# A change to a kernel

A Trainium2 kernel in raw Bass. Each change is traced through the code before it is run; then its result is given, and at the end why.

## The inputs

From the reference program:

~~~python
kernel_name = 'mk_vit_tower_d1_tok_img1024_r4_b172aa'
~~~

The reference program's inputs, by name, type and shape:

~~~text
x: float32 [8, 256, 256, 1]
L0_tok_Wa: float32 [1024, 1]
L0_tok_ba: float32 [1]
L0_tok_Wd1: float32 [3072, 3]
L0_tok_bd1: float32 [3]
L0_tok_Wd2: float32 [12288, 3]
L0_tok_bd2: float32 [3]
L0_tok_Wd3: float32 [49152, 3]
L0_tok_bd3: float32 [3]
L0_attn_A: float32 [64]
L0_attn_Wb: float32 [256, 64]
L0_attn_bb: float32 [64]
L0_attn_Wc: float32 [64, 256]
L0_attn_bc: float32 [256]
L0_attn_Wd: float32 [256, 256]
L0_attn_bd: float32 [256]
L0_attn_Wdelta: float32 [256, 64]
L0_attn_bdelta: float32 [64]
L0_ffn_clip_x: float32 [1]
L0_ffn_clip_down: float32 [1]
L0_ffn_w_gate: float32 [704, 256]
L0_ffn_w_up: float32 [704, 256]
L0_ffn_w_down: float32 [256, 704]
~~~

## The kernel

This version passes the check below. Parts that the changes do not touch are left out, as marked.

~~~python
from contextlib import ExitStack
import concourse.bass as bass
from concourse import mybir
def build_tower(nc, x, dot_weights, mixer_weights, channel_params, row_params, gate_rows, up_rows, down_rows, out):
    fp32, bf16, i16 = mybir.dt.float32, mybir.dt.bfloat16, mybir.dt.int16
    ALU, ACT, AX = mybir.AluOpType, mybir.ActivationFunctionType, mybir.AxisListType
    ABSMAX = bass.bass_isa.ReduceOp.absmax
    P = 128
    IMAGES, T, C, _ = x.shape
    HALVES = 2
    B = IMAGES // HALVES
    S = P // B
    R = T // S
    CH = C // P
    HID = P // 2
    INTER = down_rows.shape[2] - HID
    NT = INTER // P
    REST = INTER - NT * P
    TILES = NT + 1
    BLK = 512
    NBLK = HALVES * P * R // BLK
    TPB = BLK // P
    PAIR = B // 2 * T
    QMAX = 127.0
    EPS = 1e-5
    NW = 10
    A_, V_, H_, D_ = range(4)
    REF_ORDER = (H_, V_, D_)
    with ExitStack() as ctx:
        def sb(name, shape, dt=fp32):
            return ctx.enter_context(nc.sbuf_tensor(name, shape, dt))
        def sem(name):
            return ctx.enter_context(nc.semaphore(name))
# ... lines 34 to 36 left out
            def take(self, shape, dt=fp32, size=4):
                n = 1
                for k in shape[1:]:
                    n *= k
                words = n * size // 4
                v = self.tensor[0:shape[0], self.at:self.at + words]
                self.at += words
                assert self.at <= self.floats
                if dt != fp32:
                    v = v.bitcast(dt)
                names = "abcde"[:len(shape) - 1]
                sizes = dict(zip(names, shape[1:]))
                return v.rearrange(f"p ({' '.join(names)}) -> p {' '.join(names)}", **sizes) if len(names) > 1 else v
            def clear(self):
                self.at = 0
        early = Arena("early", R * C // 4 + R * C // 16 + 2 * HALVES * R * C + 2 * (R * C + R * C // 4 + R * C // 16))
        raw = Arena("raw", 3 * TILES * C * 3 // 2)
        middle = Arena("middle", 5 * HALVES * (R * C // 4 + R * C // 16 + R * C // 64))
        state_mem = Arena("state_mem", (7 * HALVES + 4 + 2 * HALVES) * PAIR)
# ... lines 56 to 129 left out
        wscale = sb("wscale", [P, 3, TILES])
# ... lines 131 to 134 left out
        wg_q = wg_f[:, 0:TILES // 2, :].rearrange("p t c -> p (t c)").bitcast(bf16).rearrange("p (t c) -> p t c", t=TILES)
        wu_q = wu_f[:, 0:TILES // 2, :].rearrange("p t c -> p (t c)").bitcast(bf16).rearrange("p (t c) -> p t c", t=TILES)
        wdn_q = wdn_f[:, 0:CH // 2, :].rearrange("p a i -> p (a i)").bitcast(bf16).rearrange("p (a i) -> p a i", a=CH)
        wqT = sb("wqT", [P, 36, P], bf16)
        diag = sb("diag", [P, CH, P])
        dn_row = sb("dn_row", [P, C])
        out_row = sb("out_row", [P, C])
# ... lines 142 to 145 left out
        xscale = sb("xscale", [P, 1])
        xinv = sb("xinv", [P, 1])
        gscale = sb("gscale", [P, 2, TILES])
        state_mem.clear()
        xq_i = state_mem.take([P, HALVES, R, C], i16, 2)
# ... lines 151 to 157 stand in the diff
        amax = sb("amax", [P, NU // 2])
        amaxg = sb("amaxg", [P, NU // 2])
        amax1 = sb("amax1", [P, 1])
        ascale = sb("ascale", [P, 1])
# ... lines 162 to 170 stand in the diff
        bank = [ctx.enter_context(nc.psum_tensor(f"bank{n}", [P, 512], fp32)) for n in range(8)]
# ... lines 172 to 177 stand in the diff
        gate_in, up_in, down_in = sem("gate_in"), sem("up_in"), sem("down_in")
        consts, pool_seq = sem("consts"), sem("pool_seq")
        ident_ready = sem("ident_ready")
        dve_seq, act_seq = sem("dve_seq"), sem("act_seq")
        bands = [sem(f"bands{n}") for n in range(HALVES)]
        bT_psum = [sem(f"bT_psum{n}") for n in range(HALVES)]
        bT_ready = [sem(f"bT_ready{n}") for n in range(HALVES)]
        dots_done, part_ready, logits_done = sem("dots_done"), sem("part_ready"), sem("logits_done")
        z_ready, ez_ready, wts_ready, v_ready = sem("z_ready"), sem("ez_ready"), sem("wts_ready"), sem("v_ready")
        var_ready, rstd_ready, nmr_ready = sem("var_ready"), sem("rstd_ready"), sem("nmr_ready")
        xn_ready, xn_late_ready, xnT_psum, xnT_ready = sem("xn_ready"), sem("xn_late_ready"), sem("xnT_psum"), sem("xnT_ready")
        proj_done, relu_ready, sp_ready = sem("proj_done"), sem("relu_ready"), sem("sp_ready")
        bbar_ready = sem("bbar_ready")
        alog_ready, edn_ready, eup_ready, hT_ready = sem("alog_ready"), sem("edn_ready"), sem("eup_ready"), sem("hT_ready")
        mix_done, mix_added, bias3_ready = sem("mix_done"), sem("mix_added"), sem("bias3_ready")
        acol_a, acol_b, acol_ready = sem("acol_a"), sem("acol_b"), sem("acol_ready")
        winv_ready, wi_ready, wq_ready = sem("winv_ready"), sem("wi_ready"), sem("wq_ready")
        wqT_psum, wqT_ready = sem("wqT_psum"), sem("wqT_ready")
        diag_ready, dn_psum = sem("diag_ready"), sem("dn_psum")
        clip_e = sem("clip_e")
        xmax_ready, gmax_ready, xinv_ready = sem("xmax_ready"), sem("gmax_ready"), sem("xinv_ready")
        xqi_ready, gscale_ready = sem("xqi_ready"), sem("gscale_ready")
# ... lines 200 to 208 stand in the diff
            def mark(self, instruction):
                self.n += 1
                instruction.then_inc(self.semaphore, 1)
                return self.n
            def wait(self, n):
                self.engine.wait_ge(self.semaphore, n)
            def link(self, instruction):
                self.wait(self.mark(instruction))
        units = []
        for k in range(NBLK):
            units += [(t, k, None) for t in range(NT)]
            if k % 2:
                units.append((NT, k - 1, k))
        unit_of = {}
        for u, (t, k0, k1) in enumerate(units):
            unit_of[t, k0] = u
            if k1 is not None:
                unit_of[t, k1] = u
        UNITS_BY_BLOCK = [sum(1 for _, k0, k1 in units if max(k0, k1 or 0) <= k) for k in range(NBLK)]
        QUANT_ORDER, BLOCK_DONE = [], {}
        for k in range(NBLK):
# ... lines 230 to 237 stand in the diff
            xv = x.rearrange("(h b) (s r) c o -> h (b s) r (c o)", h=HALVES, s=S)
            sp_eng.dma_start(xt[:, 0, 0:R // 2, :], xv[0][:, 0:R // 2, :]).then_inc(x_in[0], 16)
            sp_eng.dma_start(xt[:, 0, R // 2:R, :], xv[0][:, R // 2:R, :]).then_inc(x_in[1], 16)
            sp_eng.dma_start(wT[:, :], dot_weights).then_inc(wT_in, 16)
            sp_eng.dma_start(xt[:, 1, :, :], xv[1]).then_inc(x_in[2], 16)
            sp_eng.dma_start(rows_in[:, :], row_params).then_inc(rows_sem, 16)
            sp_eng.dma_start(cols[:, :], channel_params).then_inc(col_in, 16)
            sp_eng.dma_start(wg_f[:, :, :], gate_rows).then_inc(gate_in, 16)
            sp_eng.dma_start(wu_f[:, :, :], up_rows).then_inc(up_in, 16)
            sp_eng.dma_start(wdn_f[:, :, :], down_rows).then_inc(down_in, 16)
# ... lines 248 to 257 stand in the diff
        def _(pool):
            seq = Steps(pool, pool_seq)
            seq.mark(nc.gpsimd.memset(ident[:, :], 0.0))
            seq.link(nc.gpsimd.memset(ones[:, :], 1.0))
            nc.gpsimd.affine_select(out=ident[:, :], in_=ident[:, :], compare_op=ALU.not_equal, fill=1.0, base=0,
# ... lines 263 to 269 left out
            for level, (lo, hi) in enumerate(((0, 3), (3, 6), (6, NW))):
                for b in range(B):
                    step = seq.mark(nc.gpsimd.affine_select(
                        out=strip_mask[:, lo:hi, :], in_=strip_mask[:, lo:hi, :], compare_op=ALU.not_equal,
                        fill=0.5 ** (level + 1), base=-S * b, pattern=[[0, hi - lo], [-1, S]], channel_multiplier=1))
                    seq.wait(step)
# ... lines 276 to 297 left out
            for k in range(3):
                seq.link(nc.gpsimd.tensor_scalar(bsel[:, k, :], bpart[:, k, :], row_of3[:, k:k + 1], None, ALU.mult))
            seq.link(nc.gpsimd.tensor_tensor(bsel[:, 0, :], bsel[:, 0, :], bsel[:, 1, :], ALU.add))
            nc.gpsimd.tensor_tensor(bias3[:, :], bsel[:, 0, :], bsel[:, 2, :], ALU.add).then_inc(bias3_ready, 1)
            def inverse_std(n):
                norm, half = divmod(n, HALVES)
                pool.wait_ge(var_ready, n + 1)
                nc.gpsimd.tensor_tensor(rstd[:, norm, half, :], var[:, norm, half, :], minus_half[:, :],
                                        ALU.pow).then_inc(rstd_ready, 1)
            for n in range(2 * HALVES):
# ... lines 308 to 318 stand in the diff
        @block.tensor
        def _(pe):
            def transpose(dst, src, eye):
                return nc.tensor.transpose(dst, src, eye)
            pe.wait_ge(ident_ready, 1)
            def bands_transposed(half):
# ... lines 325 to 327 left out
                for n, piece in enumerate(pieces):
# ... lines 329 to 334 left out
                    last = transpose(own(half, n // 4)[:, (n % 4) * P:(n % 4 + 1) * P], piece, ident[:, :])
                    if n % 4 == 3:
                        last.then_inc(bT_psum[half], 1)
# ... lines 338 to 359 left out
            def ffn_weights_transposed():
                for n in range(36):
                    kind, t, c = n // 12, n // 2 % 6, n % 2
                    if n % 12 == 0:
                        pe.wait_ge(wq_ready, kind + 1)
                    if n == 0:
                        pe.wait_ge(mix_added, R // 2)
                    if n == 32:
                        pe.wait_ge(wqT_ready, 1)
# ... lines 369 to 372 left out
                    dst = own(0, n // 8 % 4)[:, :].bitcast(bf16)[:, (n % 8) * P:(n % 8 + 1) * P]
                    last = transpose(dst, src, ident16[:, :])
                    if n % 8 == 7 or n == 35:
                        last.then_inc(wqT_psum, 1)
                pe.wait_ge(diag_ready, 1)
                pe.wait_ge(wqT_ready, 2)
                for c in range(CH):
                    last = nc.tensor.matmul(own(0, 1)[:, c * P:(c + 1) * P], ones[:, :], diag[:, c, :],
                                            start=True, stop=True)
                last.then_inc(dn_psum, 1)
            def xn_transposed(half):
                for g in range(2):
                    for c in range(CH):
                        for i in range(4):
                            r = 4 * g + i
                            pe.wait_ge(xn_ready, half * R + r + 1)
                            last = transpose(own(half, 2 * g + c)[:, i * P:(i + 1) * P],
                                             xn[:, half, r, c * P:(c + 1) * P], ident[:, :])
                        last.then_inc(xnT_psum, 1)
            def projections(half):
# ... lines 393 to 395 left out
                for k, w in enumerate((wdel_t, wb_t)):
                    for pair in range(2):
                        for c in range(CH):
                            last = nc.tensor.matmul(own(half, k)[pair * HID:(pair + 1) * HID, :], w[:, c, :],
                                                    xnT[:, half, c, pair * PAIR:(pair + 1) * PAIR],
                                                    start=(c == 0), stop=(c == CH - 1))
                    last.then_inc(proj_done, 1)
            MIX = [2, 3, 0, 1]
            def mix_direct(half, banks):
                for n in banks:
                    if n == 2:
                        pe.wait_ge(relu_ready, half + 1)
                    if n == 3:
                        pe.wait_ge(bbar_ready, half + 1)
                    for i in range(2):
                        for c in range(CH):
# ... lines 412 to 423 stand in the diff
                        last = nc.tensor.matmul(dst, hv[:, 2 * n + i::R], wc_t[:, :], start=False, stop=True,
                                                skip_group_check=True)
# ... lines 426 to 446 stand in the diff
                            w = wqT[:, 12 * kind + 2 * t + c, :]
                            if k1 is None:
                                last = nc.tensor.matmul(dst[:, :], w, xqT[:, k, c, :], start=(c == 0), stop=(c == CH - 1))
                            else:
# ... lines 451 to 468 stand in the diff
            bands_transposed(1)
            dots(1)
# ... lines 471 to 491 stand in the diff
            seq = Steps(sc, act_seq)
            def coefficients():
                sc.wait_ge(col_in, 16)
                seq.mark(nc.scalar.activation(acol[:, 3:4], cols[:, 0:1], ACT.Relu))
                seq.link(nc.scalar.activation(acol[:, 0:1], cols[:, 0:1], ACT.Abs))
                seq.link(nc.scalar.activation(acol[:, 1:2], acol[:, 0:1], ACT.Exp, scale=-1.0))
                nc.scalar.activation(sig[:, 0, :], cols[:, 3:5], ACT.Exp, scale=-1.0).then_inc(clip_e, 1)
                nc.scalar.activation(acol[:, 2:3], acol[:, 1:2], ACT.Ln, bias=1.0).then_inc(acol_a, 1)
            def bands_out(half, groups):
                for g in groups:
                    sc.wait_ge(bT_psum[half], g + 1)
                    nc.scalar.activation(bandT[:, half, 4 * g:4 * g + 4, :].rearrange("p n q -> p (n q)"),
                                         own(half, g)[:, :], ACT.Copy).then_inc(bT_ready[half], 1)
            def softmax_exp(half):
                sc.wait_ge(z_ready, half + 1)
                nc.scalar.activation(ez[:, half, :], zc[:, half, :], ACT.Exp).then_inc(ez_ready, 1)
            def scale_vertical(half):
                sc.wait_ge(wts_ready, half + 1)
                for n in (2, 1, 0):
                    nc.scalar.activation(vband[n][:, half, :], band[n][:, half, V_, :], ACT.Copy,
                                         scale=wts[:, half, 3 * n + 1:3 * n + 2]).then_inc(v_ready, 1)
            def quantise_weights(kind):
                if kind == 0:
                    sc.wait_ge(winv_ready, 1)
                if kind < 2:
                    for t in range(TILES):
                        last = nc.scalar.activation((wg_i, wu_i)[kind][:, t, :], (wg_f, wu_f)[kind][:, t, :], ACT.Copy,
                                                    scale=winv[:, kind, t:t + 1])
                else:
# ... lines 521 to 534 stand in the diff
                    nc.scalar.activation(xn[:, half, r, :], h[:, half, r, :], ACT.Identity,
                                         bias=nmr[:, norm, half, r:r + 1],
                                         scale=rstd[:, norm, half, r:r + 1]).then_inc(xn_ready, 1)
            def xn_out(half):
                for g in range(2):
                    for c in range(CH):
                        k = 2 * g + c
                        sc.wait_ge(xnT_psum, 4 * half + k + 1)
                        dst = xnT[:, half, c, :].rearrange("p (q r) -> p r q", r=R)[:, 4 * g:4 * g + 4, :]
                        nc.scalar.activation(dst, own(half, k)[:, :].rearrange("p (r q) -> p r q", r=4),
                                             ACT.Copy).then_inc(xnT_ready, 1)
            def softplus(half):
                sc.wait_ge(proj_done, 2 * half + 1)
                step = seq.mark(nc.scalar.activation(za[:, half, :], own(half, 0)[:, :], ACT.Abs, bias=cols[:, 2:3]))
                nc.scalar.activation(relu[:, half, :], own(half, 0)[:, :], ACT.Relu, bias=cols[:, 2:3]).then_inc(relu_ready, 1)
                seq.wait(step)
                seq.link(nc.scalar.activation(za[:, half, :], za[:, half, :], ACT.Exp, scale=-1.0))
                nc.scalar.activation(sp[:, half, :], za[:, half, :], ACT.Ln, bias=1.0).then_inc(sp_ready, 1)
            def decays(half):
                sc.wait_ge(alog_ready, half + 1)
                v = lambda t: t[:, half, :].rearrange("p (a t) -> p a t", t=T)
                nc.scalar.activation(v(edn)[:, :, 1:T], v(alog)[:, :, 0:T - 1], ACT.Exp, scale=-1.0).then_inc(edn_ready, 1)
                nc.scalar.activation(eup[:, half, :], alog[:, half, :], ACT.Exp).then_inc(eup_ready, 1)
            nc.scalar.preload_act_table_set("natural_log_exp_and_others")
# ... lines 559 to 564 left out
            softmax_exp(1)
            scale_vertical(1)
            normalise(0, 0, range(R))
            xn_out(0)
            softplus(0)
# ... lines 570 to 605 stand in the diff
                    nc.scalar.activation(act_i[:, u, :], act[:, u, :], ACT.Copy, scale=ainv[:, :]).then_inc(acti_ready, 1)
        @block.vector
        def _(dve):
            seq = Steps(dve, dve_seq)
            tt, ts, stt = nc.vector.tensor_tensor, nc.vector.tensor_scalar, nc.vector.scalar_tensor_tensor
            def analyse_level(n, half):
                rows, width = R >> n, C >> (n + 1)
                lh = lohi[n]
                if n == 0:
                    src = xt[:, half, :, :]
                    for q in range(2 if half == 0 else 1):
                        dve.wait_ge(x_in[q if half == 0 else 2], 16)
                        rr = slice(q * R // 2, (q + 1) * R // 2) if half == 0 else slice(0, R)
                        tt(lh[:, 0, rr, :], src[:, rr, 0::2], src[:, rr, 1::2], ALU.add)
                        step = seq.mark(tt(lh[:, 1, rr, :], src[:, rr, 0::2], src[:, rr, 1::2], ALU.subtract))
                else:
                    src = band[n - 1][:, half, A_, :].rearrange("p (r c) -> p r c", r=rows)
                    tt(lh[:, 0, :, :], src[:, :, 0::2], src[:, :, 1::2], ALU.add)
                    step = seq.mark(tt(lh[:, 1, :, :], src[:, :, 0::2], src[:, :, 1::2], ALU.subtract))
                seq.wait(step)
                dst = band[n][:, half, :, :].rearrange("p b (r c) -> p b r c", c=width)
                for op, lo in ((ALU.subtract, H_), (ALU.add, A_)):
                    for k in range(2):
                        last = tt(dst[:, lo + k, :, :], lh[:, k, 0::2, :], lh[:, k, 1::2, :], op)
                last.then_inc(bands[half], 1)
                dve.wait_ge(bands[half], n + 1)
            def own_strips(half):
# ... lines 633 to 638 left out
                nc.vector.tensor_reduce(part[:, half, :], picked[:, half, :, :], AX.X, ALU.add).then_inc(part_ready, 1)
            def shifted_logits(half):
# ... lines 641 to 645 left out
                tt(zc[:, half, 0:9].rearrange("p (l j) -> p l j", j=3), l9,
                   top[:, half, :].unsqueeze(2).to_broadcast([P, 3, 3]), ALU.subtract).then_inc(z_ready, 1)
# ... lines 648 to 678 left out
            def variances(norm, half, step):
                k = (slice(None), norm, half)
                st = stats[:, norm, half, :, :]
                seq.wait(step)
                seq.mark(tt(mdif[k[0], norm, half, :], st[:, :, 1], st[:, :, 4], ALU.subtract))
                seq.link(tt(m2[k[0], norm, half, :], st[:, :, 2], st[:, :, 5], ALU.add))
                seq.mark(tt(msum[k[0], norm, half, :], st[:, :, 1], st[:, :, 4], ALU.add))
                seq.link(tt(mdif[k[0], norm, half, :], mdif[k[0], norm, half, :], mdif[k[0], norm, half, :], ALU.mult))
                seq.link(stt(m2[k[0], norm, half, :], mdif[k[0], norm, half, :], C / 4.0, m2[k[0], norm, half, :],
                             ALU.mult, ALU.add))
                ts(var[k[0], norm, half, :], m2[k[0], norm, half, :], 1.0 / C, EPS, ALU.mult, ALU.add).then_inc(var_ready, 1)
# ... lines 690 to 703 left out
            def weight_maxima(kind):
                if kind < 2:
                    dve.wait_ge((gate_in, up_in)[kind], 16)
                    src = (wg_f, wu_f)[kind][:, :, :]
                    dst = wabs[:, kind, :]
                else:
                    dve.wait_ge(down_in, 16)
                    src, dst = wdn_f[:, :, 0:INTER], wabs[:, 2, 0:CH]
                return seq.mark(nc.vector.tensor_reduce(dst, src, AX.X, ALU.max, apply_absolute_value=True))
            def weight_scales(step):
                seq.wait(step)
                for kind, n in ((0, TILES), (1, TILES), (2, CH)):
                    step = seq.mark(ts(wscale[:, kind, 0:n], wabs[:, kind, 0:n], 1.0 / QMAX, None, ALU.mult))
                seq.wait(step)
                for kind, n in ((0, TILES), (1, TILES), (2, CH)):
                    last = nc.vector.reciprocal(winv[:, kind, 0:n], wscale[:, kind, 0:n])
                last.then_inc(winv_ready, 1)
                for c in range(CH):
                    last = ts(diag[:, c, :], ident[:, :], wscale[:, 2, c:c + 1], None, ALU.mult)
                last.then_inc(diag_ready, 1)
            def clamp_weights(kind):
                dve.wait_ge(wi_ready, kind + 1)
                src, dst = ((wg_i, wg_q), (wu_i, wu_q), (wdn_i, wdn_q))[kind]
                ts(dst[:, :, :], src[:, :, :], QMAX, -QMAX - 1.0, ALU.min, ALU.max).then_inc(wq_ready, 1)
            def state_inputs(half):
                dve.wait_ge(sp_ready, half + 1)
                dve.wait_ge(relu_ready, half + 1)
                seq.link(tt(delta[:, :], relu[:, half, :], sp[:, half, :], ALU.add))
                seq.link(nc.vector.tensor_tensor_scan(csum[:, :], restart[:, :], delta[:, :], 0.0,
                                                      ALU.mult, ALU.add))
                seq.link(ts(alog[:, half, :], csum[:, :], acol[:, 4:5], -20.0, ALU.mult, ALU.max))
                ts(alog[:, half, :], alog[:, half, :], 20.0, None, ALU.min).then_inc(alog_ready, 1)
                dve.wait_ge(proj_done, 2 * half + 2)
                stt(bbar[:, half, :], own(half, 1)[:, :], cols[:, 1:2], delta[:, :],
                    ALU.add, ALU.mult).then_inc(bbar_ready, 1)
            def state(half):
                dve.wait_ge(edn_ready, half + 1)
                dve.wait_ge(bbar_ready, half + 1)
                seq.link(tt(bsh[:, :], bbar[:, half, :], edn[:, half, :], ALU.mult))
                seq.link(nc.vector.tensor_tensor_scan(hs[:, :], restart[:, :], bsh[:, :], 0.0,
                                                      ALU.mult, ALU.add))
                dve.wait_ge(eup_ready, half + 1)
# ... lines 746 to 753 stand in the diff
                    dve.wait_ge(mix_added, half * R // 2 + n + 1)
                    for i in range(2):
                        step = moments(1, half, 2 * n + i)
                return step
            def maximum(half, k, rows):
                return nc.vector.tensor_reduce(xmax[:, k:k + 1], xn[:, half, rows, :].rearrange("p r c -> p (r c)"), AX.X,
                                               ALU.max, apply_absolute_value=True)
# ... lines 761 to 774 left out
            for r in range(R):
                step = moments(0, 0, r)
            variances(0, 0, step)
# ... lines 778 to 782 left out
            for r in range(R):
                step = moments(0, 1, r)
            variances(0, 1, step)
            small_coefficients(1)
# ... lines 787 to 808 stand in the diff
                ts(xn[:, 1, r, :], h[:, 1, r, :], rstd[:, 1, 1, r:r + 1], nmr[:, 1, 1, r:r + 1], ALU.mult,
                   ALU.add).then_inc(xn_late_ready, 1)
            dve.wait_ge(xn_late_ready, R // 2)
            maximum(1, 1, slice(R // 2, R)).then_inc(xmax_ready, 1)
            dve.wait_ge(xn_ready, (HALVES + 1) * R + R // 2)
            maximum(1, 2, slice(0, R // 2)).then_inc(xmax_ready, 1)
            dve.wait_ge(gmax_ready, 1)
            seq.link(tt(gmax1[:, :], gmax[:, 0:1], gmax[:, 1:2], ALU.max))
            seq.link(stt(xscale[:, :], gmax1[:, :], gmax[:, 2:3], sig[:, 2, 0:1], ALU.max, ALU.mult))
# ... lines 818 to 841 stand in the diff
            nc.vector.reciprocal(ainv[:, :], ascale[:, :]).then_inc(ainv_ready, 1)
            dve.wait_ge(ainv_ready, 1)
            seq.mark(ts(out_row[:, :], dn_row[:, :], ascale[:, 0:1], None, ALU.mult))
            on_act = 0
            for u in QUANT_ORDER:
                if u in ROUND_ON_DVE:
                    seq.link(ts(act_i[:, u, :], act[:, u, :], ainv[:, 0:1], None, ALU.mult))
# ... lines 849 to 868 stand in the diff
    w3, w2, w1 = (np.asarray(i[f"L0_tok_Wd{k}"]) for k in (3, 2, 1))
    level1 = w3.reshape(3, P, P, 3).transpose(2, 0, 3, 1).reshape(P, -1)
    level2 = w2.reshape(3, 32, P, 3).transpose(2, 0, 3, 1).reshape(P, -1)
    level3 = np.zeros((4, 32, 4, 32), np.float32)
    level3[0, :, 3, :] = np.asarray(i["L0_tok_Wa"]).reshape(32, 32).T
    for k, band in enumerate((2, 1, 3)):
# ... lines 875 to 882 left out
    rows = [np.asarray(i[n]) for n in ("L0_attn_bc", "L0_attn_bd", "L0_tok_bd3", "L0_tok_bd2", "L0_tok_bd1", "L0_tok_ba")]
# ... lines 884 to 905 left out
~~~

## The check

Each version is built for the chip and then run in the instruction-level simulator with its race detector on. The run must end, and the outputs must be finite and agree with the reference within bounds. A version can fail by a data race, a semaphore race, a deadlock, NaN or inf, wrong values, a read of memory that it has not written, or a refusal by the build. The simulator fills memory that was never written with NaN and refuses most reads of bytes that still belong to an earlier tile. The race detector takes semaphore waits and drains, with what follows from them, as order. Queue order serves between TensorE's matmuls and transposes, except in the row-tile case below; on another engine it does not order a compute instruction's write after an earlier compute instruction's read, whatever the distance. It also counts as data races, when nothing orders them, two engines on one PSUM bank and 32-partition quadrant, reads included; two matmuls from different row tiles of one tiling mode into one bank and quadrant; and two Pool instructions in which different Q7 cores both read or both write the same 16 partitions, the cores being counted from each operand's start partition. A wait on an engine's compute instruction covers its earlier compute instructions. Most reads of SBUF or PSUM bytes last written under another tensor's name are refused, padding included.

## Change 1, to the kernel above

~~~diff
--- before.py
+++ after.py
@@ -151,7 +151,7 @@
         xq = state_mem.take([P, HALVES, R, C], bf16, 2)
         xqT = state_mem.take([P, NBLK, CH, BLK], bf16, 2)
         NU = NBLK * NT + NBLK // 2
-        SIL = 3
+        SIL, UPS = 5, 2
         silu = state_mem.take([P, SIL, BLK])
         early.clear()
         act = early.take([P, NU, BLK])
@@ -162,9 +162,11 @@
         ainv = sb("ainv", [P, 1])
         raw.clear()
         act_i = raw.take([P, NU, BLK], i16, 2)
+        up_s = raw.take([P, UPS, BLK])
         middle.clear()
         act_q = middle.take([P, NU, BLK], bf16, 2)
         NPAIR = HALVES * R // 2
+        state_mem.clear()
         scaled = state_mem.take([P, 4, 2 * C])
         early.clear()
         res = early.take([P, NPAIR, 2 * C])
@@ -172,6 +174,10 @@
         OWN = [4, 0]
         def own(half, k):
             return bank[OWN[half] + k]
+        def xq_bank(k, c):
+            n = 6 + c if k == 0 else 6 + (k + 1) % 2
+            at = 0 if k == 0 else c * BLK
+            return bank[n][:, :].bitcast(bf16)[:, at:at + BLK]
         x_in = [sem(f"x_in{n}") for n in range(3)]
         wT_in = sem("wT_in")
         mixer_in, col_in, rows_sem = sem("mixer_in"), sem("col_in"), sem("rows_sem")
@@ -200,9 +206,10 @@
         xq_ready, xqT_psum, xqT_ready = sem("xq_ready"), sem("xqT_psum"), sem("xqT_ready")
         gate_done, up_done, silu_ready, act_ready = sem("gate_done"), sem("up_done"), sem("silu_ready"), sem("act_ready")
         amax_ready, amaxg_ready, ainv_ready = sem("amax_ready"), sem("amaxg_ready"), sem("ainv_ready")
+        xqT0_ready, up_out, pool_act_ready = sem("xqT0_ready"), sem("up_out"), sem("pool_act_ready")
         acti_ready, actq_ready = sem("acti_ready"), sem("actq_ready")
         down_done, scaled_ready, res_ready = sem("down_done"), sem("scaled_ready"), sem("res_ready")
-        last_res_ready, stored = sem("last_res_ready"), sem("stored")
+        dve_res_ready, stored = sem("dve_res_ready"), sem("stored")
         class Steps:
             def __init__(self, engine, semaphore):
                 self.engine, self.semaphore, self.n = engine, semaphore, 0
@@ -230,8 +237,14 @@
             if k % 2 == 0:
                 QUANT_ORDER.append(unit_of[NT, k])
             QUANT_ORDER += [unit_of[t, k] for t in range(NT)]
-            BLOCK_DONE[QUANT_ORDER[-1]] = k
-        ROUND_ON_DVE = QUANT_ORDER[0::3]
+            BLOCK_DONE[k] = len(QUANT_ORDER)
+        ROUND_ON_DVE = QUANT_ORDER[0:6:2] + QUANT_ORDER[6::3]
+        POOL_PAIRS = (0, 2, 4)
+        POOL_UNITS = range(1, len(units) - 3, 3)
+        def pool_units(n):
+            return sum(1 for u in range(n) if u in POOL_UNITS)
+        def dve_units(n):
+            return n - pool_units(n)
         block = ctx.enter_context(nc.Block())
         @block.sync
         def _(sp_eng):
@@ -248,10 +261,10 @@
             sp_eng.dma_start(mixer_w[:, :], mixer_weights).then_inc(mixer_in, 16)
             ov = out.rearrange("(h b) (s q r) c -> h q (b s) (r c)", h=HALVES, s=S, r=2)
             for n in range(NPAIR):
-                if n < NPAIR - 1:
-                    sp_eng.wait_ge(res_ready, n + 1)
+                if n in POOL_PAIRS:
+                    sp_eng.wait_ge(res_ready, POOL_PAIRS.index(n) + 1)
                 else:
-                    sp_eng.wait_ge(last_res_ready, 1)
+                    sp_eng.wait_ge(dve_res_ready, n + 1 - sum(1 for m in POOL_PAIRS if m < n))
                 sp_eng.dma_start(ov[n // (R // 2)][n % (R // 2)], res[:, n, :]).then_inc(stored, 16)
             sp_eng.wait_ge(stored, 16 * NPAIR)
         @block.gpsimd
@@ -308,11 +321,16 @@
                 inverse_std(n)
             pool.wait_ge(xmax_ready, 3)
             nc.gpsimd.partition_all_reduce(gmax[:, :], xmax[:, :], P, ABSMAX).then_inc(gmax_ready, 1)
+            for m, u in enumerate(POOL_UNITS):
+                pool.wait_ge(silu_ready, u + 1)
+                pool.wait_ge(up_out, m + 1)
+                nc.gpsimd.tensor_tensor(act[:, u, :], up_s[:, m % UPS, :], silu[:, u % SIL, :],
+                                        ALU.mult).then_inc(pool_act_ready, 1)
             pool.wait_ge(amax_ready, NU // 2)
             nc.gpsimd.partition_all_reduce(amaxg[:, :], amax[:, :], P, ABSMAX).then_inc(amaxg_ready, 1)
-            for n in range(NPAIR - 1):
+            for n in POOL_PAIRS:
                 half, g = divmod(n, R // 2)
-                pool.wait_ge(scaled_ready, n + 1)
+                pool.wait_ge(scaled_ready, POOL_PAIRS.index(n) + 1)
                 nc.gpsimd.tensor_tensor(res[:, n, :], scaled[:, n % 4, :],
                                         h[:, half, 2 * g:2 * g + 2, :].rearrange("p r c -> p (r c)"),
                                         ALU.add).then_inc(res_ready, 1)
@@ -412,12 +430,12 @@
                             nc.tensor.matmul(own(half, MIX[n])[:, i * C:(i + 1) * C], xnT[:, half, c, 2 * n + i::R],
                                              wd_t[:, c, :], start=(i == 0 and c == 0), stop=False,
                                              skip_group_check=True)
-            def mix_state(half):
+            def mix_state(half, banks):
                 if half == 0:
                     pe.wait_ge(bias3_ready, 1)
                 pe.wait_ge(hT_ready, 2 * half + 2)
                 hv = hT[:, half, :, :].rearrange("p a t -> p (a t)")
-                for n in range(R // 2):
+                for n in banks:
                     for i in range(2):
                         dst = own(half, MIX[n])[:, i * C:(i + 1) * C]
                         nc.tensor.matmul(dst, ones3[:, :], bias3[:, :], start=False, stop=False, skip_group_check=True)
@@ -426,21 +444,29 @@
                     last.then_inc(mix_done, 1)
             def xq_transposed(k):
                 pe.wait_ge(xq_ready, k + 1)
-                if k >= 2:
-                    pe.wait_ge(xqT_ready, k - 1)
-                dst = bank[6 + k % 2][:, :].bitcast(bf16)
+                if k % 2:
+                    pe.wait_ge(xqT_ready, (k + 1) // 2)
                 for c in range(CH):
+                    dst = xq_bank(k, c)
                     for i in range(TPB):
                         half, r = divmod(k * TPB + i, R)
-                        last = transpose(dst[:, (c * TPB + i) * P:(c * TPB + i + 1) * P],
+                        last = transpose(dst[:, i * P:(i + 1) * P],
                                          xq[:, half, r, c * P:(c + 1) * P], ident16[:, :])
-                last.then_inc(xqT_psum, 1)
+                    if c == CH - 1 or k == 0:
+                        last.then_inc(xqT_psum, 1)
             def gate_up(u):
                 t, k0, k1 = units[u]
                 pe.wait_ge(xqT_ready, max(k0, k1 or 0) + 1)
+                if k0 == 0:
+                    pe.wait_ge(xqT0_ready, 1)
                 for kind, done in ((0, gate_done), (1, up_done)):
                     if u >= 3:
-                        pe.wait_ge((silu_ready, act_ready)[kind], u - 2)
+                        if kind == 0:
+                            pe.wait_ge(silu_ready, u - 2)
+                        elif u - 3 in POOL_UNITS:
+                            pe.wait_ge(up_out, pool_units(u - 2))
+                        else:
+                            pe.wait_ge(act_ready, dve_units(u - 2))
                     dst = bank[2 * (u % 3) + kind]
                     for n, k in enumerate((k0,) if k1 is None else (k0, k1)):
                         for c in range(CH):
@@ -451,18 +477,29 @@
                                 last = nc.tensor.matmul(dst[n * REST:(n + 1) * REST, :], w[:, 0:REST],
                                                         xqT[:, k, c, :], start=(c == 0), stop=(c == CH - 1))
                     last.then_inc(done, 1)
+            wdT = wqT[:, 24:36, :].rearrange("p (t c) n -> p t (c n)", c=CH)
+            def down_tile(n, i, t, start, stop):
+                k = 2 * n // TPB
+                q = (2 * n + i) % TPB
+                rows = slice(0, P) if t < NT else slice((k % 2) * REST, (k % 2 + 1) * REST)
+                return nc.tensor.matmul(bank[n][:, i * C:(i + 1) * C],
+                                        act_q[rows, unit_of[t, k], q * P:(q + 1) * P], wdT[rows, t, :],
+                                        start=start, stop=stop, skip_group_check=True)
+            def down_first_block():
+                for m, t in enumerate((NT, *range(NT))):
+                    pe.wait_ge(actq_ready, m + 1)
+                    for n in range(TPB // 2):
+                        for i in range(2):
+                            last = down_tile(n, i, t, start=(m == 0 and i == 0), stop=(m == NT))
+                        if m == NT:
+                            last.then_inc(down_done, 1)
             def down(n):
-                k = 2 * n // TPB
-                pe.wait_ge(actq_ready, k + 1)
-                wdT = wqT[:, 24:36, :].rearrange("p (t c) n -> p t (c n)", c=CH)
+                pe.wait_ge(actq_ready, BLOCK_DONE[2 * n // TPB])
                 for i in range(2):
-                    q = (2 * n + i) % TPB
                     for t in range(TILES):
-                        rows = slice(0, P) if t < NT else slice((k % 2) * REST, (k % 2 + 1) * REST)
-                        last = nc.tensor.matmul(bank[n][:, i * C:(i + 1) * C],
-                                                act_q[rows, unit_of[t, k], q * P:(q + 1) * P], wdT[rows, t, :],
-                                                start=(t == 0), stop=(t == TILES - 1))
-                last.then_inc(down_done, 1)
+                        last = down_tile(n, i, t, start=(t == 0), stop=(t == NT))
+                    if i == 1 or n == NPAIR - 1:
+                        last.then_inc(down_done, 1)
             bands_transposed(0)
             dots(0)
             logits(0)
@@ -471,21 +508,24 @@
             logits(1)
             xn_transposed(0)
             projections(0)
-            mix_direct(0, (0, 1))
+            mix_direct(0, (0, 1, 2))
             xn_transposed(1)
             projections(1)
-            mix_direct(0, (2, 3))
-            mix_state(0)
-            mix_direct(1, (0, 1, 2, 3))
+            mix_direct(0, (3,))
+            mix_state(0, range(R // 2))
+            for n in range(R // 2):
+                mix_direct(1, (n,))
+                mix_state(1, (n,))
             ffn_weights_transposed()
-            mix_state(1)
             xq_transposed(0)
             for k in range(NBLK):
-                if k + 1 < NBLK:
-                    xq_transposed(k + 1)
-                for u in range(UNITS_BY_BLOCK[k - 1] if k else 0, UNITS_BY_BLOCK[k]):
+                first = UNITS_BY_BLOCK[k - 1] if k else 0
+                for u in range(first, UNITS_BY_BLOCK[k]):
+                    if u == first + 2 and k + 1 < NBLK:
+                        xq_transposed(k + 1)
                     gate_up(u)
-            for n in range(NPAIR):
+            down_first_block()
+            for n in range(TPB // 2, NPAIR):
                 down(n)
         @block.scalar
         def _(sc):
@@ -521,14 +561,15 @@
                     for c in range(CH):
                         last = nc.scalar.activation(wdn_i[:, c, :], wdn_f[:, c, :], ACT.Copy, scale=winv[:, 2, c:c + 1])
                 last.then_inc(wi_ready, 1)
-            def ffn_weights_out():
-                for g in range(5):
+            def ffn_weights_out(groups):
+                for g in groups:
                     n = min(8, 36 - 8 * g)
                     sc.wait_ge(wqT_psum, g + 1)
                     nc.scalar.activation(wqT[:, 8 * g:8 * g + n, :].rearrange("p n q -> p (n q)"),
                                          own(0, g % 4)[:, :].bitcast(bf16)[:, 0:n * P], ACT.Copy).then_inc(wqT_ready, 1)
-                sc.wait_ge(dn_psum, 1)
-                nc.scalar.activation(dn_row[:, :], own(0, 1)[:, 0:C], ACT.Copy).then_inc(wqT_ready, 1)
+                if 4 in groups:
+                    sc.wait_ge(dn_psum, 1)
+                    nc.scalar.activation(dn_row[:, :], own(0, 1)[:, 0:C], ACT.Copy).then_inc(wqT_ready, 1)
             def normalise(norm, half, rows):
                 sc.wait_ge(nmr_ready, norm * HALVES + half + 1)
                 for r in rows:
@@ -570,36 +611,51 @@
             normalise(0, 1, range(R))
             decays(0)
             xn_out(1)
-            for kind in range(3):
-                quantise_weights(kind)
             softplus(1)
+            quantise_weights(0)
             decays(1)
-            ffn_weights_out()
+            quantise_weights(1)
+            quantise_weights(2)
             normalise(1, 0, range(R))
+            ffn_weights_out(range(3))
             normalise(1, 1, range(R // 2))
+            ffn_weights_out(range(3, 5))
+            nc.scalar.preload_act_table_set("silu_and_others")
             def xq_out(k):
-                sc.wait_ge(xqT_psum, k + 1)
+                sc.wait_ge(xqT_psum, k + 2)
                 nc.scalar.activation(xqT[:, k, :, :].rearrange("p c t -> p (c t)"),
-                                     bank[6 + k % 2][:, :].bitcast(bf16), ACT.Copy).then_inc(xqT_ready, 1)
+                                     bank[6 + (k + 1) % 2][:, :].bitcast(bf16), ACT.Copy).then_inc(xqT_ready, 1)
             def round_input(k):
                 half, g = divmod(k, R // TPB)
                 rows = slice(g * TPB, (g + 1) * TPB)
                 nc.scalar.activation(xq_i[:, half, rows, :], xn[:, half, rows, :], ACT.Copy,
                                      scale=xinv[:, :]).then_inc(xqi_ready, 1)
             sc.wait_ge(xinv_ready, 1)
-            for k in range(1, NBLK):
-                round_input(k)
-                if k < 3:
-                    xq_out(k - 1)
+            round_input(1)
+            sc.wait_ge(xqT_psum, 1)
+            nc.scalar.activation(xqT[:, 0, 0, :], xq_bank(0, 0), ACT.Copy).then_inc(xqT_ready, 1)
             sc.wait_ge(gscale_ready, 1)
             for u, (t, k0, k1) in enumerate(units):
-                if u in UNITS_BY_BLOCK[0:2]:
-                    xq_out(2 + UNITS_BY_BLOCK.index(u))
+                if u in (3, 6):
+                    round_input(2 + (u == 6))
+                for k in range(1, NBLK):
+                    if u == (UNITS_BY_BLOCK[k - 2] if k > 1 else 0) + 2:
+                        xq_out(k)
                 sc.wait_ge(gate_done, u + 1)
                 if u >= SIL:
-                    sc.wait_ge(act_ready, u - SIL + 1)
+                    if u - SIL in POOL_UNITS:
+                        sc.wait_ge(pool_act_ready, pool_units(u - SIL + 1))
+                    else:
+                        sc.wait_ge(act_ready, dve_units(u - SIL + 1))
                 nc.scalar.activation(silu[:, u % SIL, :], bank[2 * (u % 3)][:, :], ACT.Silu,
                                      scale=gscale[:, 0, t:t + 1]).then_inc(silu_ready, 1)
+                if u in POOL_UNITS:
+                    sc.wait_ge(up_done, u + 1)
+                    m = pool_units(u)
+                    if m >= UPS:
+                        sc.wait_ge(pool_act_ready, m - UPS + 1)
+                    nc.scalar.activation(up_s[:, m % UPS, :], bank[2 * (u % 3) + 1][:, :], ACT.Copy,
+                                         scale=gscale[:, 1, t:t + 1]).then_inc(up_out, 1)
             sc.wait_ge(ainv_ready, 1)
             for u in QUANT_ORDER:
                 if u not in ROUND_ON_DVE:
@@ -746,8 +802,8 @@
                 for pair in range(2):
                     p = slice(pair * HID, (pair + 1) * HID)
                     tt(hT[p, half, pair, :], eup[p, half, :], hs[p, :], ALU.mult).then_inc(hT_ready, 1)
-            def add_mix(half):
-                for n in range(R // 2):
+            def add_mix(half, pairs):
+                for n in pairs:
                     dve.wait_ge(mix_done, half * R // 2 + n + 1)
                     rows = h[:, half, 2 * n:2 * n + 2, :].rearrange("p r c -> p (r c)")
                     tt(rows, own(half, (2, 3, 0, 1)[n])[:, :], rows, ALU.add).then_inc(mix_added, 1)
@@ -787,22 +843,23 @@
             step = weight_maxima(0)
             centre(0, 1)
             state_inputs(0)
-            for kind in (1, 2):
-                step = weight_maxima(kind)
-            weight_scales(step)
+            weight_maxima(1)
             state(0)
+            weight_scales(weight_maxima(2))
+            state_inputs(1)
             clamp_weights(0)
+            add_mix(0, (0, 1))
+            state(1)
+            step = add_mix(0, (2, 3))
+            variances(1, 0, step)
             clamp_weights(1)
-            step = add_mix(0)
-            variances(1, 0, step)
-            state_inputs(1)
             clamp_weights(2)
+            add_mix(1, (0, 1))
             centre(1, 0)
-            state(1)
+            step = add_mix(1, (2, 3))
+            variances(1, 1, step)
             dve.wait_ge(xn_ready, (HALVES + 1) * R)
             maximum(0, 0, slice(0, R)).then_inc(xmax_ready, 1)
-            step = add_mix(1)
-            variances(1, 1, step)
             centre(1, 1)
             dve.wait_ge(nmr_ready, 4)
             for r in range(R // 2, R):
@@ -818,24 +875,36 @@
             nc.vector.reciprocal(xinv[:, :], xscale[:, :]).then_inc(xinv_ready, 1)
             dve.wait_ge(xinv_ready, 1)
             seq.link(ts(xq_i[:, 0, 0:TPB, :], xn[:, 0, 0:TPB, :], xinv[:, 0:1], None, ALU.mult))
-            for k in range(NBLK):
+            def clamp_input(k):
                 half, g = divmod(k, R // TPB)
                 rows = slice(g * TPB, (g + 1) * TPB)
                 if k:
                     dve.wait_ge(xqi_ready, k)
                 ts(xq[:, half, rows, :], xq_i[:, half, rows, :], QMAX, -QMAX - 1.0, ALU.min, ALU.max).then_inc(xq_ready, 1)
-                if k == 0:
-                    ts(gscale[:, :, :], wscale[:, 0:2, :], xscale[:, 0:1], None, ALU.mult).then_inc(gscale_ready, 1)
-                    dve.wait_ge(gscale_ready, 1)
+            clamp_input(0)
+            ts(gscale[:, :, :], wscale[:, 0:2, :], xscale[:, 0:1], None, ALU.mult).then_inc(gscale_ready, 1)
+            clamp_input(1)
+            dve.wait_ge(xqT_psum, 2)
+            nc.vector.tensor_copy(xqT[:, 0, 1, :], xq_bank(0, 1)).then_inc(xqT0_ready, 1)
+            dve.wait_ge(gscale_ready, 1)
+            def pair_maximum(m):
+                dve.wait_ge(act_ready, dve_units(2 * m + 2))
+                if pool_units(2 * m + 2):
+                    dve.wait_ge(pool_act_ready, pool_units(2 * m + 2))
+                nc.vector.tensor_reduce(amax[:, m:m + 1], act[:, 2 * m:2 * m + 2, :].rearrange("p a t -> p (a t)"),
+                                        AX.X, ALU.max, apply_absolute_value=True).then_inc(amax_ready, 1)
             for u, (t, k0, k1) in enumerate(units):
-                dve.wait_ge(silu_ready, u + 1)
-                dve.wait_ge(up_done, u + 1)
-                stt(act[:, u, :], bank[2 * (u % 3) + 1][:, :], gscale[:, 1, t:t + 1], silu[:, u % SIL, :],
-                    ALU.mult, ALU.mult).then_inc(act_ready, 1)
-                if u % 2:
-                    dve.wait_ge(act_ready, u + 1)
-                    nc.vector.tensor_reduce(amax[:, u // 2:u // 2 + 1], act[:, u - 1:u + 1, :].rearrange("p a t -> p (a t)"),
-                                            AX.X, ALU.max, apply_absolute_value=True).then_inc(amax_ready, 1)
+                if u not in POOL_UNITS:
+                    dve.wait_ge(silu_ready, u + 1)
+                    dve.wait_ge(up_done, u + 1)
+                    stt(act[:, u, :], bank[2 * (u % 3) + 1][:, :], gscale[:, 1, t:t + 1], silu[:, u % SIL, :],
+                        ALU.mult, ALU.mult).then_inc(act_ready, 1)
+                if u in (5, 8):
+                    clamp_input(2 + (u == 8))
+                if u % 2 == 0 and u >= 4:
+                    pair_maximum(u // 2 - 2)
+            for m in (NU // 2 - 2, NU // 2 - 1):
+                pair_maximum(m)
             dve.wait_ge(amaxg_ready, 1)
             seq.link(nc.vector.tensor_reduce(amax1[:, :], amaxg[:, :], AX.X, ALU.max))
             seq.link(tt(ascale[:, :], amax1[:, :], sig[:, 2, 1:2], ALU.mult))
@@ -849,20 +918,30 @@
                 else:
                     on_act += 1
                     dve.wait_ge(acti_ready, on_act)
-                last = ts(act_q[:, u, :], act_i[:, u, :], QMAX, -QMAX - 1.0, ALU.min, ALU.max)
-                if u in BLOCK_DONE:
-                    last.then_inc(actq_ready, 1)
+                ts(act_q[:, u, :], act_i[:, u, :], QMAX, -QMAX - 1.0, ALU.min, ALU.max).then_inc(actq_ready, 1)
+            def residual(n, first, tiles):
+                half, g = divmod(n, R // 2)
+                cut = slice(first * C, (first + tiles) * C)
+                rows = h[:, half, 2 * g:2 * g + 2, :].rearrange("p r c -> p (r c)")[:, cut]
+                step = tt(scaled[:, n % 4, cut].rearrange("p (i c) -> p i c", i=tiles),
+                          bank[n][:, cut].rearrange("p (i c) -> p i c", i=tiles),
+                          out_row[:, :].unsqueeze(1).to_broadcast([P, tiles, C]), ALU.mult)
+                if n in POOL_PAIRS:
+                    step.then_inc(scaled_ready, 1)
+                else:
+                    seq.link(step)
+                    step = tt(res[:, n, cut], scaled[:, n % 4, cut], rows, ALU.add)
+                    if first + tiles == 2:
+                        step.then_inc(dve_res_ready, 1)
             for n in range(NPAIR):
                 dve.wait_ge(down_done, n + 1)
-                half, g = divmod(n, R // 2)
-                if n >= 4:
-                    dve.wait_ge(res_ready, n - 3)
-                tt(scaled[:, n % 4, :].rearrange("p (i c) -> p i c", i=2),
-                   bank[n][:, :].rearrange("p (i c) -> p i c", i=2),
-                   out_row[:, :].unsqueeze(1).to_broadcast([P, 2, C]), ALU.mult).then_inc(scaled_ready, 1)
-            dve.wait_ge(scaled_ready, NPAIR)
-            tt(res[:, NPAIR - 1, :], scaled[:, (NPAIR - 1) % 4, :],
-               h[:, HALVES - 1, R - 2:R, :].rearrange("p r c -> p (r c)"), ALU.add).then_inc(last_res_ready, 1)
+                if n >= 4 and n - 4 in POOL_PAIRS:
+                    dve.wait_ge(res_ready, POOL_PAIRS.index(n - 4) + 1)
+                if n < NPAIR - 1:
+                    residual(n, 0, 2)
+            residual(NPAIR - 1, 0, 1)
+            dve.wait_ge(down_done, NPAIR + 1)
+            residual(NPAIR - 1, 1, 1)
 def laid_out(i):
     import numpy as np
     P, C, HID = 128, 256, 64
~~~

### Trace

1. Diff, in order.
- `SIL, UPS = 5, 2`; `up_s` is new in the raw arena; `state_mem.clear()` now comes before `scaled`.
- `xq_bank` maps the input transposes onto banks 6 and 7.
- New semaphores are `xqT0_ready`, `up_out`, `pool_act_ready` and `dve_res_ready`.
- `BLOCK_DONE` becomes a count; `POOL_PAIRS` and `POOL_UNITS` split work between engines.
- Sync: stores wait on two semaphores. Pool: multiplies some units and adds pairs 0, 2, 4.
- PE: mix order, `xq_transposed`, `gate_up` waits, `down_tile`, `down_first_block` and `down`, with an extra `down_done` for the last pair.
- ACT: reordered weight work, `xq_out`, `up_s` copies.
- DVE: split `add_mix`, `clamp_input`, `pair_maximum`, per-unit `actq_ready`, and `residual` with pair 7 in two parts.

2. Sizes. The code implies C=256, CH=2, R=8, NBLK=4, TPB=4, NT=5, REST=64, NPAIR=8, NU=22 and PAIR=512. The state arena holds 22*512 = 11264 words, and `xq_i`, `xq`, `xqT` and `silu` take 2048+2048+2048+2560 = 8704. The raw arena holds 6912 words, and 5632 for `act_i` plus 1024 for `up_s` is 6656. Both fit.

3. Do the arena overlays collide? `scaled` takes words 0 to 2047, which are `xq_i`. DVE reads `xq_i` in `clamp_input`, increments `xq_ready`, and PE, ACT and the quantising chain follow before any `down_done`. `up_s` lies over old weight space. Its first writer, ACT, has already run `ffn_weights_out(range(3, 5))`, whose `wqT_psum` waits cover the PE transposes, and those waited for the clamps through `wq_ready`. Both overlays are ordered.

4. Input transposes. `xqT_psum` reaches 2 at k=0 (banks 6 and 7), then 3, 4, 5. `xq_out(k)` waits for k+2. For k=1, bank 6 is reused after `xqT_ready` 1, which is the ACT read of bank 6. For k=2, bank 7 is reused after PE has passed `pe.wait_ge(xqT0_ready, 1)` in `gate_up(0)`, which covers the DVE read. For k=3, bank 6 is reused after `xqT_ready` 2. The counts agree.

5. Could the FFN interleave deadlock? The units by block, counted cumulatively, are [5, 11, 16, 22]. PE transposes k=1, 2, 3 before units 2, 7, 13, and ACT copies out at the same units. `round_input(2)` and `round_input(3)` run at ACT units 3 and 6, and their clamps follow DVE units 5 and 8. PE needs `xq_ready` 3 at unit 7 and 4 at unit 13, and every producer stands earlier. No cycle appears.

6. `POOL_UNITS` is 1, 4, 7, 10, 13, 16. Before up bank reuse at u=4, PE waits for `up_out` at `pool_units(2)` = 1. At u=5 it waits for `act_ready` at `dve_units(3)` = 2, which are units 0 and 2. Silu slot 1 at u=6 waits for `pool_act_ready` 1. At m=2, `up_s` slot 0 waits for `pool_act_ready` 1. Pool reads only SBUF operands, so its lack of PSUM access is respected. The last maxima, m=9 and m=10, wait for 6 pool units and for `dve_units(20)` = 14, then `dve_units(22)` = 16. All 22 units are covered.

7. Mix reordering. `mix_direct(0, (0, 1, 2))` keeps the `relu_ready` wait for n=2 and (3,) keeps `bbar_ready`. `mix_state(1)` waits for `hT_ready` 4. DVE supplies it in `state(1)`, after `add_mix(0, (0, 1))`, which needs only half 0. PE then reaches the weight transposes, which need `mix_added` 4, supplied by `add_mix(0, (2, 3))`. ACT reaches `quantise_weights(1)` after `decays(1)`, whose `alog_ready` comes from the earlier `state_inputs(1)`. No engine waits on a later instruction of its own chain.

8. Does DVE rewrite a `scaled` slot too soon? n=4 and n=6 wait for `res_ready` 1 and 2. n=5 rewrites slot 1, which DVE read at n=1; `seq.link(step)` at n=3 waits for a later DVE instruction and covers that read. n=7 rewrites slot 3, read at n=3, and the link at n=5 covers it. The `res` words lie over `act` units, whose rounding reads are all linked or waited through `acti_ready`. These accesses are ordered.

9. Counts on `down_done`. `down_first_block` raises it to 2 after the last tile, once per bank. `down(2)` to `down(6)` raise it to 7. `down(7)` gives 8 after i=0 and 9 after i=1, by `if i == 1 or n == NPAIR - 1: last.then_inc(down_done, 1)`. DVE waits for 8, runs `residual(NPAIR - 1, 0, 1)`, then waits for `NPAIR + 1` = 9. The count is reachable, so there is no hang.

10. What does PE do once `down_done` is 8? With i=1 it issues six matmuls into `bank[n][:, i * C:(i + 1) * C]`, that is bank 7, columns 256 to 511, all partitions. Between i=0 and i=1 it has no wait; the only wait in `down` is `actq_ready` at the top. At the same point DVE reads `bank[n][:, cut]` with cut 0 to 255 of bank 7, also on all partitions. Could the disjoint columns save it? The Trainium skill's PSUM page says that a TensorE write and a VectorE read on one bank and quadrant collide even at disjoint columns, and it asks for guarding by bank and quadrant. The check counts this pair as a data race.

11. Is there an indirect order? The DVE read follows only `down_done` 8, which the last i=0 matmul provides. PE's i=1 matmuls depend on nothing that DVE does after that, and DVE's wait for 9 comes after its first read. In both directions the pair is unordered. The earlier pairs escape because they increment only at i=1, and `down_first_block` increments for a bank only after both its column halves.

12. Weighing. The arena overlays, the input transposes, the Pool handoff and the slot reuse all close. The one fault found is bank 7, where the split last pair lets DVE read columns 0 to 255 while PE still writes columns 256 to 511. No order exists on any schedule, so the race detector is expected to report it. The forecast is a data race of the PSUM bank kind.

Verdict before the run: it fails with a data race (chance of passing: 4 in 100).

### Result

The version failed with a data race.

~~~text
PsumBankConflict: PSUM bank conflict (core 0): PE WRITE(bank7) and the earlier Activation READ(bank7) both use PSUM bank 7, partitions 0-31, and nothing orders them: the earlier instruction is Activation instruction #87 and engine PE is only synchronized with Activation instructions through #86.
Prior Instruction I-957 : ACT Activation wait:S[wqT_psum]>=4 out=[dt.bfloat16@wqT_set+3072:[[4608, 128], [1, 1024]]] in=[dt.bfloat16@bank7_set:[[1024, 128], [1, 1024]], 0, 1, 0] func=ActivationFunctionType.Copy  update:S[wqT_ready]++1
Current Instruction I-525 :  PE Matmult out=[dt.bfloat16@bank7_set:[[1024, 128], [1, 128]]] in=[dt.bfloat16@ident16_set:[[128, 128], [1, 128]], dt.bfloat16@state_mem_set+4224:[[22528, 128], [1, 128]]] start_tensor_calc=True stop_tensor_calc=True is_transpose=True tile_size=(128, 128) tile_position=(0, 0) 
~~~

## Trying a fix

The PE write is the transpose of `xq` for k=0, c=1: `state_mem_set+4224` is 4096 + 128, and `xq_bank(0, 1)` is bank 7. The earlier ACT read fills `wqT` from 3072, group 3 of `ffn_weights_out`, whose `own(0, 3)` is also bank 7. The change moved groups 3 and 4 behind `normalise(1, 1, range(R // 2))`. `xq_ready` 1 descends from `xn_ready` 28, that is #86; group 3 is #87. A repair can order that read before the transpose: `wqT_ready` 4 counts exactly it. Banks 4 and 5 are covered by `xqT_ready` 1. Step 10 found the other unguarded bank 7, the split last pair. Its second half can go to bank 0, free once `scaled_ready` is 1, which keeps the split.

~~~diff
--- before.py
+++ after.py
@@ -179,4 +179,6 @@
             at = 0 if k == 0 else c * BLK
             return bank[n][:, :].bitcast(bf16)[:, at:at + BLK]
+        def down_bank(n, i):
+            return bank[0 if n == NPAIR - 1 and i == 1 else n]
         x_in = [sem(f"x_in{n}") for n in range(3)]
         wT_in = sem("wT_in")
@@ -445,4 +447,6 @@
             def xq_transposed(k):
                 pe.wait_ge(xq_ready, k + 1)
+                if k == 0:
+                    pe.wait_ge(wqT_ready, 4)
                 if k % 2:
                     pe.wait_ge(xqT_ready, (k + 1) // 2)
@@ -483,5 +487,5 @@
                 q = (2 * n + i) % TPB
                 rows = slice(0, P) if t < NT else slice((k % 2) * REST, (k % 2 + 1) * REST)
-                return nc.tensor.matmul(bank[n][:, i * C:(i + 1) * C],
+                return nc.tensor.matmul(down_bank(n, i)[:, i * C:(i + 1) * C],
                                         act_q[rows, unit_of[t, k], q * P:(q + 1) * P], wdT[rows, t, :],
                                         start=start, stop=stop, skip_group_check=True)
@@ -497,4 +501,6 @@
                 pe.wait_ge(actq_ready, BLOCK_DONE[2 * n // TPB])
                 for i in range(2):
+                    if n == NPAIR - 1 and i == 1:
+                        pe.wait_ge(scaled_ready, 1)
                     for t in range(TILES):
                         last = down_tile(n, i, t, start=(t == 0), stop=(t == NT))
@@ -925,5 +931,5 @@
                 rows = h[:, half, 2 * g:2 * g + 2, :].rearrange("p r c -> p (r c)")[:, cut]
                 step = tt(scaled[:, n % 4, cut].rearrange("p (i c) -> p i c", i=tiles),
-                          bank[n][:, cut].rearrange("p (i c) -> p i c", i=tiles),
+                          down_bank(n, first)[:, cut].rearrange("p (i c) -> p i c", i=tiles),
                           out_row[:, :].unsqueeze(1).to_broadcast([P, tiles, C]), ALU.mult)
                 if n in POOL_PAIRS:
~~~

ACT makes `wqT_ready` 4 from transposes that PE has already issued, so the new wait cannot close a cycle. The last half pair writes bank 0 only after DVE has read pair 0 there, and `scaled_ready` 1 needs only `down_done` 1. That wait also orders the two row tiles used in bank 0. DVE reads the same bank through `down_bank`, and the counts stay. The remaining risk is a fault behind these two, in the reordered ACT and DVE work or in left-out lines. Chance of passing: 82 in 100.

The patched version passed the check.

The pass confirms that the five hunks together leave nothing for the check to report; it was not run on a chip. The patch cures the bank 7 fault by ordering ACT's read before the first write. The new wait stands above both `c` passes, so the bank 6 transposes are held too, more than they need. The last pair keeps its split, but its second half now waits for `scaled_ready` 1. The `down_bank` hunks were not tested alone.

## Why change 1 failed

The check's rule of one engine at a time on a PSUM bank and quadrant, reads included, decides it; the Trainium skill's PSUM page shares it. In the passing kernel `ffn_weights_out()` stood before both `normalise(1, ...)` calls, so the `xn_ready` wait covered it, and k=0 used bank 6. A chip would be exposed too (not run): an early transpose could overwrite weights not yet copied, or collide with the read.

The trace in hindsight. The race reported has a different cause from the one forecast: step 10 decided on the last pair's split, while the message names the first input transposes. Step 12 is false where it says "The arena overlays, the input transposes, the Pool handoff and the slot reuse all close": the k=0 transposes into bank 7 do not close, so the one fault it found is not the only one. Step 4 looked at reuse for k=1, 2, 3 and left out what held bank 7 before k=0.

The fault of steps 10 and 11 stands in the failing version's code, though the message does not report it (not run alone). The patched version lacks it: `down_bank` moves the second half of pair 7 to bank 0, after `pe.wait_ge(scaled_ready, 1)` covers DVE's read of that bank.

To carry over. When a change moves a PSUM copy-out later on its engine, or gives the bank a new or earlier writer, find the wait that orders that first write after the bank's previous reader, not only the waits between later reuses.
